# A change to a kernel

A Trainium2 kernel in Tile. Each change is traced through the code before it is run; then its result is given, and at the end why.

## The inputs

The reference program's inputs, by name, type and shape:

~~~text
x: float32 [32, 256, 256]
ctx_1024: float32 [32, 256, 256]
mask_1x1xSxS2_ik0: int32 [1, 1, 256, 256]
L0_attn_Wqa: float32 [256, 64]
L0_attn_Wqb: float32 [64, 256]
L0_attn_Wkva: float32 [256, 32]
L0_attn_Wkvb: float32 [32, 128]
L0_attn_Wout: float32 [256, 256]
L0_attn_bout: float32 [256]
L0_xattn_wq: float32 [256, 256]
L0_xattn_bq: float32 [256]
L0_xattn_wk: float32 [256, 256]
L0_xattn_bk: float32 [256]
L0_xattn_wv: float32 [256, 256]
L0_xattn_bv: float32 [256]
L0_xattn_wo: float32 [256, 256]
L0_xattn_bo: float32 [256]
L0_ffn_w1: float32 [1024, 256]
L0_ffn_b1: float32 [1024]
L0_ffn_w2: float32 [256, 1024]
L0_ffn_b2: float32 [256]
~~~

## The kernel

This version passes the check below.

~~~python
from contextlib import ExitStack
import numpy as np
import concourse.bass as bass
import concourse.tile as tile
from concourse import mybir
from concourse.masks import make_identity
from concourse._compat import with_exitstack
F32 = mybir.dt.float32
F32R = mybir.dt.float32r
BF16 = mybir.dt.bfloat16
F16 = mybir.dt.float16
F8 = mybir.dt.float8e4
I32 = mybir.dt.int32
AF = mybir.ActivationFunctionType
ALU = mybir.AluOpType
AX = mybir.AxisListType
PSUM = bass.MemoryType.PSUM
B, S, E = 32, 256, 256
H, KVH, D = 16, 4, 16
QL, KVL, FF = 64, 32, 1024
P = 128
G = 4
HB = 32
TOK = 2 * S
NI = B * S // TOK
NT = TOK // P
EC = E // P
FC = FF // P
SCALE = D ** -0.5
NEG_CAUSAL = -1.0e30
NEG_MASK = -float(2 ** 32)
HIGHEST = 3.0e38
NO_CAP = float(2 ** 100)
EPS = 1e-5
@with_exitstack
def decoder_layer(
    ctx: ExitStack,
    tc: tile.TileContext,
    x, ctxT, mask,
    w_a, w_q, w_k, w_v, w_out, b_out,
    x_wq, x_bq, x_wk, x_bk, x_wv, x_bv, x_wo, x_bo,
    f_w1, f_b1, f_w2, f_b2,
    cossin, ones2, low, sel,
    out,
):
    nc = tc.nc
    const = ctx.enter_context(tc.tile_pool(name="const", bufs=1))
    act = ctx.enter_context(tc.tile_pool(name="act", bufs=2))
    sm = ctx.enter_context(tc.tile_pool(name="sm", bufs=2))
    p_sc = ctx.enter_context(tc.tile_pool(name="p_sc", bufs=3, space=PSUM))
    p_mm = ctx.enter_context(tc.tile_pool(name="p_mm", bufs=2, space=PSUM))
    def mm_bank(name):
        return p_mm.tile([P, 512], F32, tag="mm", name=name)
    def two_banks(name):
        return p_sc.tile([P, 2, 512], F32, tag="sc", name=name)
    def fetch(t, src):
        nc.sync.dma_start(out=t, in_=src)
        return t
    def load(name, src):
        return fetch(const.tile(list(src.shape), src.dtype, name=name), src)
    def load_x(i):
        xt = act.tile([P, NT, E], F32, tag="x", name=f"x_{i}", bufs=5)
        return fetch(xt, x[i * TOK : (i + 1) * TOK, :].rearrange("(t p) e -> p t e", p=P))
    def load_ctx(i):
        ct = act.tile([P, EC, TOK], F32, tag="ctxT", name=f"ctxT_{i}", bufs=1)
        return fetch(ct, ctxT[:, i * TOK : (i + 1) * TOK].rearrange("(c p) t -> p c t", p=P))
    half = const.tile([P, NT], F32, name="half")
    nc.vector.memset(half, -0.5)
    ident = const.tile([P, P], F32, name="ident")
    make_identity(nc, ident)
    ident_r = const.tile([P, P], F32R, name="ident_r")
    nc.vector.tensor_copy(ident_r, ident)
    mask_t = act.tile([P, 2, 2, S], F32, tag="x", name="mask_t", bufs=5)
    first = load_x(0)
    wa_sb = load("wa_sb", w_a)
    bout_sb = load("bout_sb", b_out)
    wk_f = fetch(sm.tile([P, 2, E], F32, tag="hl", name="wk_f", bufs=3), w_k)
    wq_f = fetch(sm.tile([P, 2, E], F32, tag="hl", name="wq_f", bufs=3), w_q)
    cs_sb = load("cs_sb", cossin)
    wv_f = fetch(sm.tile([P, KVH * D], F32, tag="ms", name="wv_f"), w_v)
    low_sb = load("low_sb", low)
    ones2_f = fetch(sm.tile([P, P], F32, tag="nmT", name="ones2_f"), ones2)
    sel_f = fetch(act.tile([4 * H, 4, P], F32, tag="oT", name="sel_f"), sel)
    wk_s = const.tile([P, 2, E], F32R, name="wk_s")
    wq_s = [const.tile([P, 2, E], F32R, name=f"wq_{h}") for h in "hl"]
    wv_s = const.tile([P, KVH * D], F32R, name="wv_s")
    ones2_sb = const.tile([P, P], F32R, name="ones2_sb")
    sel_sb = const.tile([4 * H, 4, P], F32R, name="sel_sb")
    causal_qk = const.tile([P, S], BF16, name="causal_qk")
    mb_qk = const.tile([P, 2, S], BF16, name="mb_qk")
    cap_kq = const.tile([P, 2, S], BF16, name="cap_kq")
    keep = const.tile([P, S], BF16, name="keep")
    w2_q = const.tile([P, FC, E], F8, name="w2_q")
    b2_q = const.tile([P, E], F16, name="b2_q")
    def latent_weights():
        nc.scalar.copy(wq_s[0], wq_f)
        nc.gpsimd.tensor_tensor(wq_s[1], wq_f, wq_s[0].bitcast(F32), ALU.subtract)
        for w, f in ((wk_s, wk_f), (wv_s, wv_f)):
            hi = sm.tile(list(f.shape), F32R, tag="t", name="hi_w")
            nc.scalar.copy(hi, f)
            nc.vector.scalar_tensor_tensor(w, hi.bitcast(F32), low_sb, f, ALU.mult, ALU.add)
    def score_constants():
        nc.vector.tensor_copy(ones2_sb, ones2_f)
        nc.gpsimd.tensor_copy(sel_sb, sel_f)
        tri_f = sm.tile([P, S], F32, tag="t", name="tri_f")
        nc.gpsimd.memset(tri_f, 0.0)
        nc.gpsimd.affine_select(
            out=tri_f, in_=tri_f, compare_op=ALU.is_ge, fill=NEG_CAUSAL,
            base=P, pattern=[[-1, S]], channel_multiplier=1,
        )
        nc.vector.tensor_copy(causal_qk, tri_f)
    def striped(name, shape, n, column):
        tiles = []
        for i in range(n):
            t = const.tile(shape, F32, name=f"{name}_{i}")
            nc.gpsimd.memset(t, 0.0)
            if column is not None:
                nc.gpsimd.memset(t[:, :, :, column : column + 1], 1.0)
            tiles.append(t)
        return tiles
    maxima = [t.bitcast(F32R) for t in striped("maxima", [P, 2, 4, HB], 2, None)]
    v_self = striped("v_self", [P, NT, KVH, HB], 1, 1)[0]
    v_cross = striped("v_cross", [P, NT, H, HB], 1, 1)[0]
    mask_sb = mask_t[:, 0].bitcast(I32)
    w2_f = [
        act.tile([P, FC // 2, E], F32, tag=tag, name=f"w2_f{h}", bufs=1)
        for h, tag in enumerate(("hq", "xnF"))
    ]
    b2_f = sm.tile([P, E], F32, tag="y16", name="b2_f", bufs=1)
    later = {}
    for name, src in (
        ("xwk", x_wk), ("xbk", x_bk), ("xwv", x_wv), ("xbv", x_bv), ("wout", w_out),
        ("xwq", x_wq), ("xbq", x_bq), ("xwo", x_wo), ("xbo", x_bo), ("w1", f_w1), ("b1", f_b1),
    ):
        later[name] = (const.tile(list(src.shape), src.dtype, name=f"{name}_sb"), src)
    xwk_sb, xbk_sb, xwv_sb, xbv_sb, wout_sb, xwq_sb, xbq_sb, xwo_sb, xbo_sb, w1_sb, b1_sb = (
        t for t, _ in later.values()
    )
    def fetch_later(*names):
        for n in names:
            fetch(*later[n])
    def fetch_mask():
        fetch(mask_sb, mask.rearrange("(c p) k -> p c k", p=P))
    def fetch_w2(h):
        fetch(w2_f[h], f_w2[:, h * FC // 2 : (h + 1) * FC // 2, :])
        if h == 1:
            fetch(b2_f, f_b2)
    def cross_mask():
        masked = mask_t[:, 1]
        nc.vector.tensor_scalar(masked, mask_sb, 0.0, None, ALU.is_equal)
        allm = const.tile([P, 2], F32, name="allm")
        nc.vector.tensor_reduce(allm, masked, AX.X, ALU.min)
        keep_c = const.tile([P, 2], F32, name="keep_c")
        nc.vector.tensor_scalar(keep_c, allm, -1.0, 1.0, ALU.mult, ALU.add)
        keep_t = act.tile([P, 3, P], F32, tag="oT", name="keep_t")
        nc.vector.memset(keep_t[:, 2], 1.0)
        for c in range(2):
            nc.vector.tensor_scalar(
                masked[:, c, :], masked[:, c, :], keep_c[:, c : c + 1], NEG_MASK,
                ALU.mult, ALU.mult,
            )
            nc.vector.tensor_scalar(
                keep_t[:, c], keep_t[:, 2], keep_c[:, c : c + 1], None, ALU.mult
            )
        nc.vector.tensor_copy(mb_qk, masked)
        return masked, keep_t
    def cross_mask_rows(masked):
        ps = mm_bank("ps_mb")
        for kc in range(2):
            for qc in range(2):
                nc.tensor.transpose(
                    ps[:, kc * S + qc * P : kc * S + (qc + 1) * P],
                    masked[:, qc, kc * P : (kc + 1) * P], ident,
                )
        nc.vector.tensor_scalar(
            cap_kq.rearrange("p c q -> p (c q)"), ps, NO_CAP / -NEG_MASK, NO_CAP, ALU.mult, ALU.add
        )
    def kept_rows(keep_t):
        ps = mm_bank("ps_keep")
        for c in range(2):
            nc.tensor.matmul(
                ps[:, c * P : (c + 1) * P], keep_t[:, c], ident, start=True, stop=True
            )
        nc.vector.tensor_copy(keep, ps[:, :S])
    def values_bias():
        rows = act.tile([P, 3, P], F32, tag="oT", name="bias_rows")
        nc.vector.memset(rows[:, 2], 1.0)
        ps = mm_bank("ps_bias")
        for c in range(EC):
            nc.vector.tensor_scalar(rows[:, c], rows[:, 2], xbv_sb[:, c : c + 1], None, ALU.mult)
            nc.tensor.matmul(
                ps[:, :E], rows[:, c], xwo_sb[:, c, :], start=(c == 0), stop=(c == EC - 1)
            )
        nc.vector.tensor_tensor(xbo_sb, ps[:, :E], xbo_sb, ALU.add)
    def quantized(h):
        nc.vector.tensor_copy(
            w2_q[:, h * FC // 2 : (h + 1) * FC // 2, :], w2_f[h], saturate=False
        )
        if h == 1:
            nc.vector.tensor_copy(b2_q, b2_f)
    class Norm:
        def __init__(self, xin, name):
            self.x, self.name = xin, name
            self.stats = sm.tile([P, NT, 6], F32, tag="stats", name=f"stats_{name}")
            self.mv = sm.tile([P, NT, 2], F32, tag="mv", name=f"mv_{name}")
            self.ve = sm.tile([P, NT], F32, tag="ve", name=f"ve_{name}")
            self.rstd = sm.tile([P, NT], F32, tag="rstd", name=f"rstd_{name}")
            self.shift = sm.tile([P, NT], F32, tag="shift", name=f"shift_{name}")
            self.xn = act.tile([P, NT, E], F32, tag="xn", name=f"xn_{name}", bufs=1)
        def moments(self, t2):
            two = slice(2 * t2, 2 * t2 + 2)
            for t in range(2 * t2, 2 * t2 + 2):
                nc.vector.bn_stats(self.stats[:, t, :], self.x[:, t, :])
                nc.vector.bn_aggr(self.mv[:, t, :], self.stats[:, t, :])
            nc.gpsimd.tensor_scalar(self.ve[:, two], self.mv[:, two, 1], EPS, None, ALU.add)
            nc.gpsimd.tensor_tensor(self.rstd[:, two], self.ve[:, two], half[:, two], ALU.pow)
            nc.gpsimd.tensor_scalar(self.ve[:, two], self.mv[:, two, 0], -1.0, None, ALU.mult)
            nc.gpsimd.tensor_tensor(self.shift[:, two], self.ve[:, two], self.rstd[:, two], ALU.mult)
        def scaled(self, t2, row):
            two = slice(2 * t2, 2 * t2 + 2)
            for t in range(2 * t2, 2 * t2 + 2):
                nc.scalar.activation(
                    self.xn[:, t, :], self.x[:, t, :], AF.Identity,
                    bias=self.shift[:, t : t + 1], scale=self.rstd[:, t : t + 1],
                )
            if row is not None:
                nc.gpsimd.tensor_tensor(
                    self.x[:, two, :], self.x[:, two, :],
                    row.unsqueeze(1).to_broadcast([P, 2, E]), ALU.add,
                )
    def transposed(xn, xnT, c, name):
        ps = mm_bank(f"ps_T_{name}_{c}")
        for t in range(NT):
            nc.tensor.transpose(ps[:, t * P : (t + 1) * P], xn[:, t, c * P : (c + 1) * P], ident)
        nc.scalar.copy(xnT[:, c, :], ps)
    def spread(job, t, part, e):
        queue = nc.scalar if job.first and e == 1 else nc.sync
        queue.dma_start(out=t, in_=part[e * 64 : (e + 1) * 64])
    def queries(job, c, hl):
        for e in range(2):
            g = 2 * c + e
            t = act.tile([P, TOK], F32R, tag=f"q{g}{job.set}", name=f"q{g}_{job.name}", bufs=1)
            rows = t.bitcast(F32).rearrange("(r s) t -> s r t", s=2)
            for s in range(2):
                spread(job, rows[s], hl[:, s, :].bitcast(F32), e)
            job.q[g] = t
    def keys(job, c, hl):
        for e in range(2):
            g = 2 * c + e
            t = act.tile([P, 2, TOK], F32R, tag=f"k{g}{job.set}", name=f"k{g}_{job.name}", bufs=1)
            rows = t.bitcast(F32).rearrange("(r s) h t -> s r h t", s=2)
            for s in range(2):
                spread(job, rows[s], hl.bitcast(F32), e)
            job.k[g] = [t[:, h, :] for h in range(2)]
    def halves(name):
        return sm.tile([P, 2, TOK], F32R, tag="hl", name=f"hl_{name}", bufs=3)
    def split(name, r, n=P):
        hl = halves(name)
        nc.scalar.copy(hl[:n, 0, :], r[:n])
        nc.gpsimd.tensor_tensor(hl[:n, 1, :], r[:n], hl[:n, 0, :].bitcast(F32), ALU.subtract)
        return hl
    def rope(name, parts, a, b, r):
        ps = mm_bank(f"ps_r_{name}")
        for m in range(2):
            for n, w in enumerate(parts):
                nc.tensor.matmul(
                    ps[:, m * S : (m + 1) * S], w[:, m, :], a[:, b * S : (b + 1) * S],
                    start=(n == 0), stop=(n == len(parts) - 1),
                )
        t = sm.tile([P, 2, S], F32, tag="t", name=f"t_{name}")
        nc.vector.tensor_tensor(t, ps.rearrange("p (m s) -> p m s", m=2), cs_sb, ALU.mult)
        nc.gpsimd.tensor_tensor(r[:, b * S : (b + 1) * S], t[:, 0, :], t[:, 1, :], ALU.add)
    def dense_pair(ps, t2, lhs, w, chunks):
        for t in range(2):
            for c in range(chunks):
                o = (2 * t2 + t) * P
                nc.tensor.matmul(
                    ps[:, t * E : (t + 1) * E], lhs[:, c, o : o + P], w[:, c, :],
                    start=(c == 0), stop=(c == chunks - 1),
                )
    class Job:
        def __init__(self, name, n, causal):
            self.name, self.set, self.causal, self.first = name, n % 2, causal, n == 0
            self.q, self.k = {}, {}
            self.num = {}
            self.mx, self.nmT, self.wT = {}, {}, {}
    units = [(g, b) for g in range(G) for b in range(2)]
    turn = [0]
    def row_max(job, u):
        g, b = units[u]
        mx = maxima[turn[0] % len(maxima)]
        turn[0] += 1
        pts = [two_banks(f"s1_{job.name}_{u}_{hp}") for hp in range(2)]
        for c in range(2):
            w = (c + 1) * P if job.causal else S
            for n, k_ in enumerate(job.k[g]):
                for j in range(4):
                    r = j * HB
                    nc.tensor.matmul(
                        pts[j // 2][:, j % 2, c * S : c * S + w],
                        job.q[g][r : r + HB, b * S + c * P : b * S + (c + 1) * P],
                        k_[r : r + HB, b * S : b * S + w],
                        start=(c == 0 and n == 0), stop=(c == 1 and n == 1),
                    )
        m = sm.tile([P, 2, 4], F32, tag="m", name=f"m_{job.name}_{u}")
        for j in range(4):
            for c in range(2):
                w = (c + 1) * P if job.causal else S
                ms = sm.tile([P, S], F32, tag="ms", name=f"ms_{job.name}_{u}_{j}_{c}")
                nc.vector.tensor_tensor_reduce(
                    ms[:, :w], pts[j // 2][:, j % 2, c * S : c * S + w],
                    causal_qk[:, S - w :] if job.causal else mb_qk[:, c, :],
                    -1.0, HIGHEST, ALU.add, ALU.min, m[:, c, j : j + 1],
                )
        nc.gpsimd.tensor_copy(mx[:, :, :, 0], m)
        nc.gpsimd.tensor_tensor(
            mx[:, :, :, 1], m, mx.bitcast(F32)[:, :, :, 0], ALU.subtract
        )
        job.mx[u] = mx
    def max_rows(job, u):
        mx = job.mx.pop(u)
        ps = mm_bank(f"ps_max_{job.name}_{u}")
        for c in range(2):
            nc.tensor.matmul(
                ps[:, c * P : (c + 1) * P], mx[:, c].rearrange("p j r -> p (j r)"), ident_r,
                start=True, stop=True,
            )
        nmT = sm.tile([P, S], F32R, tag="nmT", name=f"nmT_{job.name}_{u}")
        nc.scalar.copy(nmT, ps[:, :S])
        job.nmT[u] = nmT
    waiting = []
    def catch_up():
        cap = cap_kq.rearrange("p c q -> p (c q)").unsqueeze(1).to_broadcast([P, 2, 2 * S])
        while waiting:
            wT = waiting.pop(0)
            nc.vector.tensor_tensor(wT, wT, cap, ALU.min)
    def weigh(job, u):
        g, b = units[u]
        nmT = job.nmT.pop(u)
        pts = [two_banks(f"s2_{job.name}_{u}_{hp}") for hp in range(2)]
        for c in range(2):
            q0 = c * P if job.causal else 0
            kc = slice(b * S + c * P, b * S + (c + 1) * P)
            for n in range(3):
                for j in range(4):
                    r = j * HB
                    nc.tensor.matmul(
                        pts[j // 2][:, j % 2, c * S : c * S + S - q0],
                        job.k[g][n][r : r + HB, kc] if n < 2 else ones2_sb[r : r + HB, :],
                        job.q[g][r : r + HB, b * S + q0 : (b + 1) * S]
                        if n < 2 else nmT[r : r + HB, q0:S],
                        start=(c == 0 and n == 0), stop=(c == 1 and n == 2),
                    )
        job.wT[u] = pts
    def exponential(job, u, hp):
        n = S + P if job.causal else 2 * S
        for pt in [job.wT[u][hp]]:
            wT = sm.tile([P, 2, 2 * S], F32, tag=f"wT{hp}", name=f"wT_{job.name}_{u}_{hp}", bufs=3)
            nc.scalar.activation(wT[:, :, :n], pt[:, :, :n], AF.Exp, scale=SCALE)
            if job.causal:
                for jj in range(2):
                    o = wT[:, jj, :].rearrange("p (c x) -> p c x", c=4)[:, ::2, :]
                    nc.gpsimd.affine_select(
                        out=o, in_=o, compare_op=ALU.is_ge, fill=0.0, base=0,
                        pattern=[[0, 2], [1, P]], channel_multiplier=-1,
                    )
            else:
                waiting.append(wT)
            job.wT[u][hp] = wT
    def values(job, u):
        g, b = units[u]
        av = mm_bank(f"av_{job.name}_{u}")
        wTs = job.wT.pop(u)
        for c in range(2):
            q0 = c * P if job.causal else 0
            for j in range(4):
                head = g if job.causal else 4 * g + j
                nc.tensor.matmul(
                    av[j * HB : (j + 1) * HB, q0:S],
                    job.v[:, 2 * b + c, head, :],
                    wTs[j // 2][:, j % 2, c * S : c * S + S - q0],
                    start=(c == 0), stop=(c == 1),
                )
        if b == 0:
            job.num[g] = sm.tile([P, TOK], F32, tag="num", name=f"num_{job.name}_{g}")
        nc.scalar.copy(job.num[g][:, b * S : (b + 1) * S], av[:, :S])
        if b == 1:
            gather(job, g, job.num.pop(g))
    def gather(job, g, num):
        if g == 0:
            job.oT = act.tile([P, EC, TOK], F32, tag="oT", name=f"oT_{job.name}")
            job.den = sm.tile([2 * H, S], F32, tag="den", name=f"den_{job.name}", bufs=1)
        for b in range(2):
            nc.sync.dma_start(
                out=job.den[b * H + 4 * g : b * H + 4 * g + 4, :],
                in_=num[1::HB, b * S : (b + 1) * S],
            )
        nc.sync.dma_start(
            out=job.oT[g % 2 * 64 : g % 2 * 64 + 64, g // 2, :],
            in_=num.rearrange("(r s) t -> s r t", s=2)[0],
        )
    def invert(job):
        job.rec_f = sm.tile([2 * H, S], F32, tag="rec", name=f"rec_{job.name}", bufs=1)
        nc.vector.reciprocal(job.rec_f, job.den)
    def rounded(job):
        job.rec = sm.tile([4 * H, S], F32R, tag="rechl", name=f"rechl_{job.name}", bufs=1)
        hi = job.rec[: 2 * H]
        nc.scalar.copy(hi, job.rec_f)
        nc.gpsimd.tensor_tensor(job.rec[2 * H :], job.rec_f, hi.bitcast(F32), ALU.subtract)
    def divide(job, c):
        ps = mm_bank(f"ps_d_{job.name}_{c}")
        for b in range(2):
            nc.tensor.matmul(
                ps[:, b * S : (b + 1) * S], sel_sb[:, 2 * c + b, :], job.rec,
                start=True, stop=True,
            )
        nc.vector.tensor_tensor(job.oT[:, c, :], ps, job.oT[:, c, :], ALU.mult)
    jobs, steps = [], []
    order = [("a", 0), ("a", 1)]
    for i in range(NI - 2):
        order += [("x", i), ("a", i + 2)]
    order += [("x", NI - 2), ("x", NI - 1)]
    where = {}
    for n, (kind, i) in enumerate(order):
        job = Job(f"{kind}{i}", n, kind == "a")
        where[kind, i] = (8 * n, job)
        steps += [(job, u) for u in range(8)]
    places = {}
    def at(pos, fn, rank=0):
        places.setdefault(round(2 * pos), []).append((rank, fn))
    def entries(i):
        s0, ja = where["a", i]
        c0, jx = where["x", i]
        st = {}
        tight = i in (0, NI - 1)
        def load():
            st["x"] = first if i == 0 else load_x(i)
        def ln(name, t2, pos, pos2):
            def moments():
                if t2 == 0:
                    st["norm"] = Norm(st["x"], f"{name}{i}")
                st["norm"].moments(t2)
            def scaled():
                st["norm"].scaled(t2, {"a": bout_sb, "x": xbo_sb, "f": None}[name])
            at(pos + (0 if name == "a" else 0.5), moments, 1)
            at(pos2, scaled, 1)
        def tr(name):
            def run():
                tag = "xnF" if name == "f" else "xnT"
                st["xnT"] = act.tile([P, EC, TOK], F32, tag=tag, name=f"xnT_{name}{i}", bufs=1)
                for c in range(EC):
                    transposed(st["norm"].xn, st["xnT"], c, f"{name}{i}")
            return run
        def lat():
            ps = mm_bank(f"ps_lat_{i}")
            for c in range(EC):
                nc.tensor.matmul(
                    ps[: QL + KVL, :], wa_sb[:, c, :], st["xnT"][:, c, :],
                    start=(c == 0), stop=(c == EC - 1),
                )
            n = QL + KVL
            r = sm.tile([P, TOK], F32, tag="r", name=f"rlat_{i}")
            nc.scalar.copy(r[:n], ps[:n])
            hl = split(f"lat_{i}", r, n).bitcast(F32)
            st["lq"] = sm.tile([P, TOK], F32R, tag="lq", name=f"lq_{i}", bufs=1)
            st["lk"] = sm.tile([P, TOK], F32R, tag="lk", name=f"lk_{i}", bufs=1)
            for s in range(4):
                nc.sync.dma_start(
                    out=st["lk"].bitcast(F32)[s * KVL : (s + 1) * KVL], in_=hl[QL:n, s % 2, :]
                )
            for s in range(2):
                nc.sync.dma_start(
                    out=st["lq"].bitcast(F32)[s * QL : (s + 1) * QL], in_=hl[:QL, s, :]
                )
        def rotated(kind, c, pos):
            def run():
                r = st[kind, c] = sm.tile([P, TOK], F32, tag="r", name=f"r{kind}_{i}_{c}")
                parts = [w[:, :, c * P : (c + 1) * P] for w in (wq_s if kind == "q" else [wk_s])]
                for b in range(2):
                    rope(f"{kind}{i}_{c}_{b}", parts, st["l" + kind], b, r)
            def behind():
                (keys if kind == "k" else queries)(ja, c, split(f"{kind}{i}_{c}", st[kind, c]))
            at(pos, run)
            at(pos + 0.5, behind, 1)
        def value():
            ja.v = v_self
            ps = mm_bank(f"ps_v_{i}")
            for t in range(NT):
                nc.tensor.matmul(
                    ps[:, t * KVH * D : (t + 1) * KVH * D],
                    st["lk"][:, t * P : (t + 1) * P], wv_s, start=True, stop=True,
                )
            nc.scalar.copy(
                ja.v[:, :, :, 0::2],
                ps[:, : NT * KVH * D].rearrange("p (t h d) -> p t h d", t=NT, h=KVH),
            )
        def out_proj(job, w, t2):
            def run():
                ps = mm_bank(f"ps_o_{job.name}_{t2}")
                dense_pair(ps, t2, job.oT, w, EC)
                y = st["x"][:, 2 * t2 : 2 * t2 + 2, :].rearrange("p t e -> p (t e)")
                nc.vector.tensor_tensor(y, ps, y, ALU.add)
            return run
        def ctx_in():
            st["ctx"] = load_ctx(i)
        def xkey(c, pos):
            def run():
                ps = mm_bank(f"ps_xk_{i}_{c}")
                for k in range(EC):
                    nc.tensor.matmul(
                        ps, xwk_sb[:, k, c * P : (c + 1) * P], st["ctx"][:, k, :],
                        start=(k == 0), stop=(k == EC - 1),
                    )
                r = st["xk", c] = sm.tile([P, TOK], F32, tag="r", name=f"rxk_{i}_{c}")
                nc.scalar.activation(r, ps, AF.Identity, bias=xbk_sb[:, c : c + 1])
            at(pos, run)
            at(pos + 0.5, lambda: keys(jx, c, split(f"xk{i}_{c}", st["xk", c])), 1)
        def xvalue(t2):
            def run():
                jx.v = v_cross
                ps = mm_bank(f"ps_xv_{i}_{t2}")
                dense_pair(ps, t2, st["ctx"], xwv_sb, EC)
                for t in range(2):
                    nc.scalar.copy(
                        jx.v[:, 2 * t2 + t, :, 0::2],
                        ps[:, t * E : (t + 1) * E].rearrange("p (h d) -> p h d", h=H),
                    )
            return run
        def xquery(c, pos):
            def run():
                ps = mm_bank(f"ps_xq_{i}_{c}")
                for k in range(EC):
                    nc.tensor.matmul(
                        ps, xwq_sb[:, k, c * P : (c + 1) * P], st["xnT"][:, k, :],
                        start=(k == 0), stop=(k == EC - 1),
                    )
                r = st["x", c] = sm.tile([P, TOK], F32, tag="r", name=f"rx_{i}_{c}")
                nc.scalar.activation(r, ps, AF.Identity, bias=xbq_sb[:, c : c + 1])
                rb = r.rearrange("p (b s) -> p b s", b=2)
                nc.gpsimd.tensor_tensor(
                    rb, rb, keep.unsqueeze(1).to_broadcast([P, 2, S]), ALU.mult
                )
            at(pos, run)
            at(pos + 0.5, lambda: queries(jx, c, split(f"xq{i}_{c}", st["x", c])), 1)
        def hidden(f):
            def run():
                if f == 0:
                    st["hq"] = act.tile([P, FC, TOK], F8, tag="hq", name=f"hq_{i}", bufs=1)
                ps = mm_bank(f"ps_h_{i}_{f}")
                for c in range(EC):
                    nc.tensor.matmul(
                        ps, w1_sb[:, c, f * P : (f + 1) * P], st["xnT"][:, c, :],
                        start=(c == 0), stop=(c == EC - 1),
                    )
                nc.scalar.activation(
                    st["hq"][:, f, :], ps, AF.Relu, bias=b1_sb[:, f : f + 1], saturate=False
                )
            return run
        def final(t2, pos):
            def run():
                ps = mm_bank(f"ps_y_{i}_{t2}")
                dense_pair(ps, t2, st["hq"], w2_q, FC)
                y16 = sm.tile([P, 2, E], F16, tag="y16", name=f"y16_{i}_{t2}", bufs=1)
                nc.vector.tensor_tensor(
                    y16, ps.rearrange("p (t e) -> p t e", t=2),
                    b2_q.unsqueeze(1).to_broadcast([P, 2, E]), ALU.add,
                )
                y = st["x"][:, 2 * t2 : 2 * t2 + 2, :]
                nc.gpsimd.tensor_tensor(y, y, y16, ALU.add)
            def store():
                o = i * TOK + 2 * t2 * P
                nc.sync.dma_start(
                    out=out[o : o + 2 * P, :].rearrange("(t p) e -> p t e", p=P),
                    in_=st["x"][:, 2 * t2 : 2 * t2 + 2, :],
                )
            at(pos, run)
            at(pos + 0.5, store, 1)
        if i == 0:
            p = dict(load=-16, m=(-14, -13.5), n=(-13, -12.5), tr=-12, lat=-11, k=(-9, 0.5), q=(-8, 1.5), v=2.5)
        elif i == 1:
            p = dict(load=-20, m=(-8, -7), n=(-7.5, -6.5), tr=-6, lat=-5, k=(-3.5, -1.5), q=(-2.5, -0.5), v=2.5)
        else:
            p = dict(load=-27, m=(-20, -18), n=(-16.5, -15.5), tr=-14, lat=-13, k=(-11.5, -6.5), q=(-10.5, -5.5), v=1)
        at(s0 + p["load"], load)
        for c in range(2):
            ln("a", c, s0 + p["m"][c], s0 + p["n"][c])
        at(s0 + p["tr"], tr("a"))
        at(s0 + p["lat"], lat)
        for c in range(EC):
            for kind in "kq":
                rotated(kind, c, s0 + p[kind][c])
        at(s0 + p["v"], value)
        if i in (0, NI - 1):
            p = dict(inv=11.5, div=12.5, o=(13, 13.5), n=(13.5, 14), tr=14.5, q=(-1, -0.5), k=(-5, -4), ctx=-8, v=(3.5, 4))
            if i == 0:
                p.update(ctx=-13, v=(-2, 0))
        else:
            p = dict(inv=12, div=14.5, o=(15.5, 16.5), n=(18.5, 18.5), tr=20, q=(-3, -1), k=(-8, 1), ctx=-13, v=(-2, 0))
            if i == NI - 2:
                p.update(k=(-8, -1.5), v=(-2, -0.5))
        p.update({
            NI - 2: dict(inv2=13, div2=14.5, o2=(15.5, 16.5), n2=(16.5, 17.5), tr2=18, h=[18.5 + f / 2 for f in range(FC)], y=(23.5, 24)),
            NI - 1: dict(inv2=12.5, div2=14, o2=(14.5, 15), n2=(15, 15.5), tr2=16.5, h=[17 + f / 2 for f in range(FC)], y=(21, 21.5)),
        }.get(i, dict(inv2=13, div2=14.5, o2=(15.5, 16.5), n2=(16.5, 17.5), tr2=18, h=(19, 19.5, 20, 20.5, 21, 21.5, 22, 23), y=(25.5, 26.5))))
        at(s0 + p["inv"], lambda: invert(ja), 1)
        at(s0 + p["inv"] + 0.5, lambda: rounded(ja), 1)
        at(c0 + p["ctx"], ctx_in)
        at(c0 + p["inv2"], lambda: invert(jx), 1)
        at(c0 + p["inv2"] + 0.5, lambda: rounded(jx), 1)
        for c in range(EC):
            at(s0 + p["div"], lambda c=c: divide(ja, c))
            at(s0 + p["o"][c], out_proj(ja, wout_sb, c))
            ln("x", c, s0 + p["o"][c], s0 + p["n"][c])
            xquery(c, c0 + p["q"][c])
            xkey(c, c0 + p["k"][c])
            at(c0 + p["v"][c], xvalue(c))
            at(c0 + p["div2"], lambda c=c: divide(jx, c))
            at(c0 + p["o2"][c], out_proj(jx, xwo_sb, c))
            ln("f", c, c0 + p["o2"][c], c0 + p["n2"][c])
            final(c, c0 + p["y"][c])
        at(s0 + p["tr"], tr("x"))
        at(c0 + p["tr2"], tr("f"))
        for f in range(FC):
            at(c0 + p["h"][f], hidden(f))
    for i in range(NI):
        entries(i)
    at(-11.5, latent_weights)
    at(-9.5, score_constants)
    at(-1, fetch_mask)
    at(0.5, lambda: fetch_later("xwk", "xbk", "xwv", "xbv"))
    at(2.5, lambda: fetch_later("wout", "xwq", "xbq", "xwo", "xbo"))
    for h in range(2):
        at(4 + h, lambda h=h: fetch_w2(h))
    at(6, lambda: fetch_later("w1", "b1"))
    found = []
    at(4, lambda: found.extend(cross_mask()))
    at(5, lambda: cross_mask_rows(found[0]))
    at(5.5, lambda: kept_rows(found[1]))
    at(6.5, values_bias)
    for h in range(2):
        at(7.5 + h, lambda h=h: quantized(h))
    ctx.enter_context(tc.manual_schedule(engines={mybir.EngineType.PE, mybir.EngineType.DVE, mybir.EngineType.Activation, mybir.EngineType.Pool, mybir.EngineType.SP}))
    n = len(steps)
    sums = {}
    for k, (job, u) in enumerate(steps):
        sums.setdefault(k + (3 if job.causal else 4), []).append((job, u))
    for p in range(min(places), max(places) + 1):
        s, b = p // 2, p % 2
        got = lambda lag: steps[s - lag] if s >= 0 and 0 <= s - lag < n else None
        if b == 0:
            if got(0):
                row_max(*got(0))
            if got(1):
                max_rows(*got(1))
        else:
            if got(2):
                weigh(*got(2))
                exponential(*got(2), 0)
            for unit in sums.get(s, []):
                values(*unit)
            if got(2):
                exponential(*got(2), 1)
        for rank in range(2):
            for r, fn in places.get(p, []):
                if r == rank:
                    fn()
            if b == 0 and rank == 0:
                catch_up()
def _column(b):
    return np.ascontiguousarray(b.reshape(-1, P).T)
def _chunks(w):
    return np.ascontiguousarray(w.reshape(-1, P, w.shape[1]).transpose(1, 0, 2))
def _swap(w):
    return w.reshape(w.shape[0], -1, 2)[:, :, ::-1].reshape(w.shape)
def _both(w):
    return np.ascontiguousarray(np.stack([w, _swap(w)], axis=1))
def _constants():
    inv = (np.float32(1.0) / np.float32(10000.0) ** (np.arange(0, D, 2, dtype=np.float32) / np.float32(D))).astype(np.float32)
    f = np.outer(np.arange(S, dtype=np.float32), inv).astype(np.float32)
    cs = np.zeros((P // D, D, 2, S), np.float32)
    c, s = np.cos(f).T, np.sin(f).T
    cs[:, 0::2, 0], cs[:, 1::2, 0] = c, c
    cs[:, 0::2, 1], cs[:, 1::2, 1] = -s, s
    sel = np.zeros((2, 2, 2, 8, 2, 2, 8, D), np.float32)
    for b in range(2):
        for c in range(2):
            for h in range(8):
                sel[:, b, c, h, c, b, h] = 1.0
    low = np.zeros((P, 1), np.float32)
    low[2 * KVL :] = -1.0
    ones2 = np.zeros((4, HB, P), np.float32)
    ones2[:, :2] = 1.0
    return {"cossin": cs.reshape(P, 2, S), "ones2": ones2.reshape(P, P), "low": low, "sel": sel.reshape(4 * H, 4, P)}
def _layout(a):
    wkvb = a["L0_attn_Wkvb"].reshape(KVL, KVH, D, 2)
    every = lambda b: np.ascontiguousarray(np.broadcast_to(b, (P, b.shape[0])))
    return {
        "x": a["x"].reshape(B * S, E),
        "ctxT": np.ascontiguousarray(a["ctx_1024"].reshape(B * S, E).T),
        "mask": a["mask_1x1xSxS2_ik0"].reshape(S, S),
        "w_a": _chunks(np.concatenate([a["L0_attn_Wqa"], a["L0_attn_Wkva"]], axis=1)),
        "w_q": np.tile(_both(a["L0_attn_Wqb"]), (2, 1, 1)),
        "w_k": np.tile(_both(np.repeat(wkvb[..., 0], H // KVH, axis=1).reshape(KVL, H * D)), (4, 1, 1)),
        "w_v": np.tile(wkvb[..., 1].reshape(KVL, KVH * D), (4, 1)),
        "w_out": _chunks(a["L0_attn_Wout"]),
        "b_out": every(a["L0_attn_bout"]),
        "x_wq": _chunks(a["L0_xattn_wq"].T),
        "x_bq": _column(a["L0_xattn_bq"]),
        "x_wk": _chunks(a["L0_xattn_wk"].T),
        "x_bk": _column(a["L0_xattn_bk"]),
        "x_wv": _chunks(a["L0_xattn_wv"].T),
        "x_bv": _column(a["L0_xattn_bv"]),
        "x_wo": _chunks(a["L0_xattn_wo"].T),
        "x_bo": every(a["L0_xattn_bo"]),
        "f_w1": _chunks(a["L0_ffn_w1"].T),
        "f_b1": np.ascontiguousarray(a["L0_ffn_b1"].reshape(FC, P).T),
        "f_w2": _chunks(a["L0_ffn_w2"].T),
        "f_b2": every(a["L0_ffn_b2"]),
        **_constants(),
    }
def kernel(**inputs):
    import concourse.bacc as _bacc
    from concourse.bass_utils import run_bass_kernel_spmd as _run
    arrays = _layout({k: np.asarray(v) for k, v in inputs.items()})
    nc = _bacc.Bacc("TRN2", target_bir_lowering=False, num_devices=1)
    feeds, args = {}, []
    for name, v in arrays.items():
        v = np.ascontiguousarray(v)
        feeds[f"in_{name}"] = v
        args.append(
            nc.dram_tensor(f"in_{name}", v.shape, mybir.dt.from_np(v.dtype), kind="ExternalInput").ap()
        )
    args.append(nc.dram_tensor("out_y", (B * S, E), F32, kind="ExternalOutput").ap())
    with tile.TileContext(nc) as tc:
        decoder_layer(tc, *args)
    r = _run(nc, [feeds], core_ids=[0])
    return r.results[0]["out_y"].reshape(B, S, E)
~~~

## The check

Each version is built for the chip and then run in the instruction-level simulator with its race detector on. The run must end, and the outputs must be finite and agree with the reference within bounds. A version can fail by a data race, a semaphore race, a deadlock, NaN or inf, wrong values, a read of memory that it has not written, or a refusal by the build. The simulator fills memory that was never written with NaN and refuses most reads of bytes that still belong to an earlier tile. Tile gives a tile its slot at its first write; tiles of one tag take their slots in the order in which the code first writes them, while other ready work may be reordered; a deadlock over slots is found when the kernel is built.

## Change 1, to the kernel above

~~~diff
--- before.py
+++ after.py
@@ -62,7 +62,10 @@
         xt = act.tile([P, NT, E], F32, tag="x", name=f"x_{i}", bufs=5)
         return fetch(xt, x[i * TOK : (i + 1) * TOK, :].rearrange("(t p) e -> p t e", p=P))
     def load_ctx(i):
-        ct = act.tile([P, EC, TOK], F32, tag="ctxT", name=f"ctxT_{i}", bufs=1)
+        ct = act.tile(
+            [P, EC, TOK], F32, name=f"ctxT_{i}",
+            **(dict(tag="x", bufs=5) if i == NI - 1 else dict(tag="ctxT", bufs=1)),
+        )
         return fetch(ct, ctxT[:, i * TOK : (i + 1) * TOK].rearrange("(c p) t -> p c t", p=P))
     half = const.tile([P, NT], F32, name="half")
     nc.vector.memset(half, -0.5)
@@ -201,11 +204,11 @@
     class Norm:
         def __init__(self, xin, name):
             self.x, self.name = xin, name
-            self.stats = sm.tile([P, NT, 6], F32, tag="stats", name=f"stats_{name}")
-            self.mv = sm.tile([P, NT, 2], F32, tag="mv", name=f"mv_{name}")
-            self.ve = sm.tile([P, NT], F32, tag="ve", name=f"ve_{name}")
-            self.rstd = sm.tile([P, NT], F32, tag="rstd", name=f"rstd_{name}")
-            self.shift = sm.tile([P, NT], F32, tag="shift", name=f"shift_{name}")
+            self.stats = sm.tile([P, NT, 6], F32, tag="stats", name=f"stats_{name}", bufs=3)
+            self.mv = sm.tile([P, NT, 2], F32, tag="mv", name=f"mv_{name}", bufs=3)
+            self.ve = sm.tile([P, NT], F32, tag="ve", name=f"ve_{name}", bufs=3)
+            self.rstd = sm.tile([P, NT], F32, tag="rstd", name=f"rstd_{name}", bufs=3)
+            self.shift = sm.tile([P, NT], F32, tag="shift", name=f"shift_{name}", bufs=3)
             self.xn = act.tile([P, NT, E], F32, tag="xn", name=f"xn_{name}", bufs=1)
         def moments(self, t2):
             two = slice(2 * t2, 2 * t2 + 2)
@@ -415,11 +418,11 @@
                 start=True, stop=True,
             )
         nc.vector.tensor_tensor(job.oT[:, c, :], ps, job.oT[:, c, :], ALU.mult)
-    jobs, steps = [], []
-    order = [("a", 0), ("a", 1)]
-    for i in range(NI - 2):
-        order += [("x", i), ("a", i + 2)]
-    order += [("x", NI - 2), ("x", NI - 1)]
+    steps = []
+    order = [("a", 0), ("a", 1), ("a", 2), ("x", 0), ("x", 1)]
+    for i in range(3, NI - 1):
+        order += [("a", i), ("x", i - 1)]
+    order[-1:] = [("a", NI - 1), ("x", NI - 3), ("x", NI - 2), ("x", NI - 1)]
     where = {}
     for n, (kind, i) in enumerate(order):
         job = Job(f"{kind}{i}", n, kind == "a")
@@ -432,7 +435,6 @@
         s0, ja = where["a", i]
         c0, jx = where["x", i]
         st = {}
-        tight = i in (0, NI - 1)
         def load():
             st["x"] = first if i == 0 else load_x(i)
         def ln(name, t2, pos, pos2):
@@ -575,12 +577,15 @@
                 )
             at(pos, run)
             at(pos + 0.5, store, 1)
-        if i == 0:
-            p = dict(load=-16, m=(-14, -13.5), n=(-13, -12.5), tr=-12, lat=-11, k=(-9, 0.5), q=(-8, 1.5), v=2.5)
-        elif i == 1:
-            p = dict(load=-20, m=(-8, -7), n=(-7.5, -6.5), tr=-6, lat=-5, k=(-3.5, -1.5), q=(-2.5, -0.5), v=2.5)
-        else:
-            p = dict(load=-27, m=(-20, -18), n=(-16.5, -15.5), tr=-14, lat=-13, k=(-11.5, -6.5), q=(-10.5, -5.5), v=1)
+        p = dict(load=-27, m=(-20, -18), n=(-16.5, -15.5), tr=-14, lat=-13, k=(-11.5, -6.5), q=(-10.5, -5.5), v=1)
+        p.update({
+            0: dict(load=-16, m=(-14, -13.5), n=(-13, -12.5), tr=-12, lat=-11, k=(-9, 0.5), q=(-8, 1.5), v=2.5),
+            1: dict(load=-20, m=(-8, -7), n=(-7.5, -6.5), tr=-6, lat=-5, k=(-3.5, -1.5), q=(-2.5, -0.5), v=2.5),
+            2: dict(load=-19, m=(-11, -10), n=(-9.5, -8.5), tr=-8, lat=-7, k=(-5.5, -2.5), q=(-4.5, -1.5), v=2.5),
+            4: dict(n=(-15, -14.5)),
+            5: dict(load=-23),
+            NI - 1: dict(load=-20, m=(-17, -15), n=(-13.5, -12.5), tr=-12, lat=-11, k=(-9.5, -5.5), q=(-8.5, -4.5), v=2.5),
+        }.get(i, {}))
         at(s0 + p["load"], load)
         for c in range(2):
             ln("a", c, s0 + p["m"][c], s0 + p["n"][c])
@@ -590,18 +595,17 @@
             for kind in "kq":
                 rotated(kind, c, s0 + p[kind][c])
         at(s0 + p["v"], value)
-        if i in (0, NI - 1):
-            p = dict(inv=11.5, div=12.5, o=(13, 13.5), n=(13.5, 14), tr=14.5, q=(-1, -0.5), k=(-5, -4), ctx=-8, v=(3.5, 4))
-            if i == 0:
-                p.update(ctx=-13, v=(-2, 0))
-        else:
-            p = dict(inv=12, div=14.5, o=(15.5, 16.5), n=(18.5, 18.5), tr=20, q=(-3, -1), k=(-8, 1), ctx=-13, v=(-2, 0))
-            if i == NI - 2:
-                p.update(k=(-8, -1.5), v=(-2, -0.5))
+        p = dict(inv=12, div=14.5, o=(15.5, 16.5), n=(18.5, 18.5), tr=20, q=(-3, -1), k=(-8, 1), ctx=-13, v=(-2, 0))
+        p.update(inv2=13, div2=14.5, o2=(15.5, 16.5), n2=(16.5, 17.5), tr2=18, h=(19, 19.5, 20, 20.5, 21, 21.5, 22, 23), y=(25.5, 26.5))
+        eight = lambda pos: [pos + f / 2 for f in range(FC)]
         p.update({
-            NI - 2: dict(inv2=13, div2=14.5, o2=(15.5, 16.5), n2=(16.5, 17.5), tr2=18, h=[18.5 + f / 2 for f in range(FC)], y=(23.5, 24)),
-            NI - 1: dict(inv2=12.5, div2=14, o2=(14.5, 15), n2=(15, 15.5), tr2=16.5, h=[17 + f / 2 for f in range(FC)], y=(21, 21.5)),
-        }.get(i, dict(inv2=13, div2=14.5, o2=(15.5, 16.5), n2=(16.5, 17.5), tr2=18, h=(19, 19.5, 20, 20.5, 21, 21.5, 22, 23), y=(25.5, 26.5))))
+            0: dict(ctx=-21, k=(-8, -4), v=(-3, -2), inv2=12, div2=13.5, o2=(14.5, 15), n2=(15.5, 16), tr2=16.5, h=eight(17.5), y=(22.5, 23.5)),
+            1: dict(ctx=-9, k=(-6, -4), v=(3.5, 4)),
+            2: dict(ctx=-11, div=18.5, o=(19.5, 20.5), n=(26.5, 26.5), tr=28),
+            NI - 3: dict(k=(-8, -5), v=(-3, -2), inv2=12, div2=13.5, o2=(14.5, 15), n2=(15.5, 16), tr2=16.5, h=eight(17), y=(21.5, 22)),
+            NI - 2: dict(ctx=-9, k=(-7, -5), v=(3.5, 4), inv2=12, div2=13.5, o2=(14.5, 15), n2=(15.5, 16), tr2=16.5, h=eight(17), y=(22.5, 23)),
+            NI - 1: dict(ctx=-14, k=(-7, -5), v=(3.5, 4), inv2=12, div2=13.5, o2=(14, 14.5), n2=(14.5, 15), tr2=16, h=eight(17.5), y=(22, 22.5)),
+        }.get(i, {}))
         at(s0 + p["inv"], lambda: invert(ja), 1)
         at(s0 + p["inv"] + 0.5, lambda: rounded(ja), 1)
         at(c0 + p["ctx"], ctx_in)
~~~

### Trace

**Step 1. The hunks.**
- `load_ctx`: `ctxT_15` moves from tag `ctxT` (1 slot) to tag `x` (5 slots).
- `Norm`: `stats`, `mv`, `ve`, `rstd`, `shift` go from 2 to 3 slots in `sm`.
- `order`: a new sequence of the 32 jobs, which moves `job.set` and `s0` of a2 and a15, and `job.set` and `c0` of x0 and x13. The name `jobs` goes.
- `tight` goes.
- Self-attention `p`: the default plus overrides for i = 0, 1, 2, 4, 5, 15, touching tags `x`, `xn`, `xnT`, `lq`, `lk`, `q*`, `k*` and `v_self`.
- Cross and feed-forward `p`: new overrides for 0, 1, 2, 13, 14, 15, touching `ctxT`, `oT`, `den`, `rechl`, `xnF`, `hq` and `v_cross`.

**Step 2. Tile `ctxT_15` in tag `x`.** Its shape `[P, EC, TOK]` is 2·512·4 = 4096 bytes per partition; `x_i` is 4·256·4 = 4096. The slot size stands. The `Norm` growth is a few hundred bytes per partition, and the one `ctxT` slot stays. Neither `jobs` nor `tight` has a reader in the printed code.

**Step 3. The order, by hand.** NI = 16. The first five are a0, a1, a2, x0, x1 at n = 0..4. The loop for i = 3..14 appends a_i at n = 2i−1 and x_{i−1} at n = 2i. The last element, x13 at n = 28, is replaced by a15, x13, x14, x15. So a14 is n = 27 (s0 = 216), a15 n = 28 (s0 = 224), x13 c0 = 232, x14 c0 = 240, x15 c0 = 248. All 32 jobs occur once.

**Step 4. Tag `x`, five slots.** First writes: x_0 at −16, x_1 at −12, x_2 at −3, mask at −1, x_3 at 13, x_4 at 29 (the mask's last use is at 5). x_5 is loaded at 72−23 = 49, and x_0 is stored last at 24+23.5+0.5 = 48. x_6 loads at 61, x_1 ends at 59. In the middle x_i loads at 16i−35 and x_{i−5} ends at 16i−37. x_15 loads at 204, x_10 ends at 203. `ctxT_15` loads at 234, when x_11 has ended at 219. Each load has a free slot.

**Step 5. Tag `ctxT`, one slot.** ctx_0 arrives at 3 and is read until 22; ctx_1 at 23, read until 36; ctx_2 at 37, read until 49; ctx_3 at 51. ctx_13 arrives at 219, read until 230; ctx_14 at 231. Every load follows the last read before it.

**Step 6. Shared values tiles.** Self values of a job run from s0+3.5 to s0+10.5, so a directly following job needs v = 2.5; a1, a2 and a15 have it. Cross values run to c0+11.5. x1 writes at 35.5 and 36 after x0's last read at 35.5, which `values` emits before the places; x14 at 243.5 and x15 at 251.5 repeat that. The order holds.

**Step 7. Tags `xn` and `stats`.** Around 36 to 44: moments of x2 at 36, a4 at 36, f0 at 39, three live sets, three slots. `xn` goes f0 39.5–40.5, a4 41–42, x2 42.5–44. At the end, f11 transposes at 210 and a15 scales at 210.5. No overlap.

**Step 8. Tags `oT`, `den`, `rechl`.** oT_x1 starts at 37.5 and a2's projection ends at 36.5; oT_a15 starts at 228.5, x12's ends at 224.5. den_a3 is first written at 44.5, while x1 inverts at 45. Does the SP wait close a circle? The invert needs only x1's gathers, the last at 43.5, already ahead on SP. It resolves. rechl_x0 is written at 36.5 after a2 divides at 34.5.

**Step 9. Tags `lq` and `lk`, one slot each.** `lat` writes `st["lk"]` with `tag="lk"`, `bufs=1`; its readers are `rope` for kind k and `value`.
- a0: last read of lk_0 is `value` at 2.5; a1's `lat` is at 8−5 = 3. In order.
- a1: `value` reads lk_1 at 8+2.5 = 10.5, but a2's `lat` is at 16−7 = 9. The SP DMA into lk_2 must wait for the PE at 10.5. Does the PE need lk_2 sooner? a2's first k rope is at 16−5.5 = 10.5, the same place, and `entries(1)` registered its `value` before `entries(2)` registered that rope. Rows for a1's scores were spread by 8, and the `num` slots needed come from gathers at 8.5 or earlier. The wait ends.
- Middle: a4 `lat` 43, a3 `value` 41. In order.
- Last: a14 has no override for v, so v = 1 and `value` reads lk_14 at 216+1 = 217. a15 has `lat=-11`, so lk_15 is first written at 213. a15's first key rotation is at 224−9.5 = 214.5, on the PE, and it reads lk_15.

**Step 10. Following that circle.** `rotated("k", 0, 214.5)` calls `rope`, whose matmul takes `a` = `st["lk"]` of i = 15. It needs the DMA `out=st["lk"].bitcast(F32)[...]` issued on SP at 213. That DMA is the first write of lk_15 and needs the only `lk` slot. lk_14 gives it up after its last reader, the matmuls `st["lk"][:, t * P : (t + 1) * P], wv_s` of `value` for i = 14, placed at 217. Those matmuls are on the PE, behind the rope at 214.5.

Could the PE take `value` first? `tc.manual_schedule(engines={mybir.EngineType.PE, ...})` names the PE among the hand-ordered engines, so its code order is kept; the Trainium skill on TensorE also states that matmuls start and complete in program order. The same-place rescue of a2 is absent: 214.5 and 217 are five places apart. The circle is closed: PE rope → SP DMA → slot lk → PE value.

Is a second slot hidden anywhere? Both `lk` tiles come from `sm` with `bufs=1`, and the diff leaves that line alone. The companion lq_14 is last read at 216−5.5 = 210.5, before 213, so only `lk` is caught.

**Step 11. The rest, briefly.** `xnT`: a15 transposes at 212 and its `lat` reads at 213; x12's last query reads at 207; x13 starts at 220. `xnF` and `hq`: f13 hidden 249–252.5, final 254; f14 starts at 256.5 and 257; f15 at 264 and 265.5. Keys of a15 (set 0) are spread at 215, after x12's weigh for unit 3 at 213.5. These close.

**Step 12. Weighing.** One fault stands, and it does not depend on timing: the single `lk` slot is asked for by a15 while the PE, in its given order, reaches a15's rope before a14's `value`. Tile should meet it while allocating slots at build. No race, space or value fault was found ahead of it. The forecast is a deadlock over slots.

Verdict before the run: it deadlocks (chance of passing: 4 in 100).

### Result

The version deadlocked.

~~~text
DeadlockException: Deadlock detected!
Tile lk_15_24616 (needed by I-24617, InstDMACopy from kernel.py::470) is waiting for a slot of tag 'lk' of pool 'sm' (bufs=1); all of that tag's slots are held by lk_14_23425.
If the tiles on a line above must be live at the same time, raise bufs= for their tag or give some of them another tag.
  line 738, in kernel: with tile.TileContext(nc) as tc:
~~~

## Trying a fix

Steps 9 and 10 found this fault. The message's lk_15_24616, needed by I-24617, is step 9's tile wanted from `lat` at 213. Its holder lk_14_23425, in tag 'lk' of pool 'sm' with bufs=1, is the one whose `value` stands at 217, behind the rope at 214.5.

~~~diff
--- before.py
+++ after.py
@@ -585,4 +585,5 @@
             4: dict(n=(-15, -14.5)),
             5: dict(load=-23),
+            NI - 2: dict(v=-4),
             NI - 1: dict(load=-20, m=(-17, -15), n=(-13.5, -12.5), tr=-12, lat=-11, k=(-9.5, -5.5), q=(-8.5, -4.5), v=2.5),
         }.get(i, {}))
~~~

Job a14's `value` moves from 217 to 212, ahead of a15's `lat` at 213, so lk_14 is finished before lk_15 is asked for. lk_14 arrives at 203. `v_self` is free: a13's values end at 210.5 and a14's begin at 219.5. No tile or byte is added. The remaining risk is a later fault that this one hid; a recount of the last jobs' `oT`, `den`, `xn` and key tiles finds none. Chance of passing: 92 in 100.

The patched version passed the check.

The run confirms that the slot circle is gone and that the build meets no later one; the patched version was not run on a chip. It cures the fault: `value` of a14 is only placed five steps earlier, with no tile or slot added and no part of the change given up. a15's `lat`, with its key and query ropes, could instead go behind 217; that was not run.

## Why change 1 failed

The rule comes from the code and the message: with one slot, the old tile's last reader must precede, in a hand-ordered queue, any reader of the new tile.

In the passing kernel a14 and a15 lay 16 steps apart, with x13 between them: `lat` of a15 fell at a14's s0+3, after `value` at s0+1.

On a chip. The build stops while the instructions are being ordered, so no program exists and nothing reaches a chip.

The trace in hindsight. Steps 9 and 10 decided it, and they hold: the message confirms the tag, the pool, the waiting tile and the holder, while the PE half of the circle comes from the code. The pass of the patched version settles step 9's a1 to a2 case (`value` and rope both at 10.5, `value` first) and step 8's den_a3 question, since both schedules stand there unchanged. Step 4 misplaces one write: x_0 is not first written at −16. `first = load_x(0)` fetches it before any placed step, and `load` at −16 only hands over `first`. The slot count stands, because x_0 is the first tile in tag `x` either way. The trace named no second fault, and the run showed none.

To carry over. When jobs are reordered or their offsets moved under a manual schedule, compare, for each tag, the last use of the tile that holds a slot with the first write and first read of the tile that takes it over, the last pair included; with one slot these are adjacent tiles. An old use that is queued on a hand-ordered engine behind a use of the new tile closes a circle, and so does one that waits for the new tile through other engines.
